# First version of a two-layer graph-attention kernel: software-pipelined over five engines with explicit semaphores, split fp32r projections and a DRAM scratch between layers

A Trainium2 kernel in raw Bass, reviewed for correctness before it was run.

## The reference

~~~python
import numpy as np
import jax
import jax.numpy as jnp
def _softmax(x, axis=-1):
    return jax.nn.softmax(x, axis=axis)
def _gelu(x):
    return jax.nn.gelu(x, approximate=True)
def _silu(x):
    return jax.nn.silu(x)
def _sigmoid(x):
    return jax.nn.sigmoid(x)
def _layernorm(x, axis=-1, eps=1e-05):
    m = jnp.mean(x, axis=axis, keepdims=True)
    v = jnp.var(x, axis=axis, keepdims=True)
    return (x - m) / jnp.sqrt(v + eps)
def _scatter_add(tgt, idx, src, axis=0):
    return tgt.at[idx].add(src)
def _segment_sum(src, seg, n):
    return jax.ops.segment_sum(src, seg, n)
kernel_name = 'mk_adj_resnorm_d2_adj_r2_e02530'
def setup_inputs(seed: int=0):
    np.random.seed(seed)
    _w = jnp.asarray
    def _rec_inputs():
        import jax
        import jax.numpy as jnp
        _gk = jax.random.key(seed)
        x = -0.0001538 + 1 * jax.random.normal(jax.random.fold_in(_gk, 1), (16, 512, 384), jnp.float32)
        _w = (1.0 + jnp.arange(512, dtype=jnp.float32)) ** (-0.5)
        _w = _w / _w.mean()
        _pij = jnp.clip(0.0078125 * _w[:, None] * _w[None, :], 0.0, 1.0)
        _a = jax.random.uniform(jax.random.fold_in(_gk, 2), (16, 512, 512)) < _pij
        _a = jnp.logical_or(_a, jnp.swapaxes(_a, -1, -2))
        _a = jnp.logical_or(_a, jnp.eye(512, dtype=bool))
        _af = _a.astype(jnp.float32)
        _af = _af * jax.random.uniform(jax.random.fold_in(_gk, 3), (16, 512, 512), jnp.float32, 0.05, 4.42607)
        adj = _af
        return (x, adj)
    x, adj = _rec_inputs()
    def _L0_gnn_setup():
        import jax, jax.numpy as jnp
        import numpy as np
        NUM_HEADS = 12
        HIDDEN = 384
        HEAD = HIDDEN // NUM_HEADS
        B, N = (16, 256)
        key = jax.random.key(seed)
        ks = jax.random.split(key, 9)
        s = 0.02
        return {'x': jax.random.normal(ks[0], (B, N, HIDDEN), jnp.float32), 'spatial_encoding': jax.random.normal(ks[1], (B, N, N), jnp.float32), 'edge_encoding': jax.random.normal(ks[2], (B, N, N), jnp.float32), 'Wq': jax.random.normal(ks[3], (HIDDEN, HIDDEN), jnp.float32) * s, 'Wk': jax.random.normal(ks[4], (HIDDEN, HIDDEN), jnp.float32) * s, 'Wv': jax.random.normal(ks[5], (HIDDEN, HIDDEN), jnp.float32) * s, 'bv': jax.random.normal(ks[6], (HIDDEN,), jnp.float32) * s, 'Wo': jax.random.normal(ks[7], (HIDDEN, HIDDEN), jnp.float32) * s, 'bo': jax.random.normal(ks[8], (HIDDEN,), jnp.float32) * s}
    _L0_gnn_all = _L0_gnn_setup()
    _L0_gnn_in = {k: v for k, v in _L0_gnn_all.items() if k in ('Wq', 'Wk', 'Wv', 'bv', 'Wo', 'bo')}
    del _L0_gnn_all
    def _L1_gnn_setup():
        import jax, jax.numpy as jnp
        import numpy as np
        B, N, D, H = (8, 512, 384, 12)
        HD = D // H
        def _split_heads(x):
            b, n, _ = x.shape
            return x.reshape(b, n, H, HD).transpose(0, 2, 1, 3)
        key = jax.random.key(seed)
        ks = jax.random.split(key, 10)
        input_graph = jax.random.normal(ks[0], (B, N, D), dtype=jnp.float32)
        u = jax.random.uniform(ks[1], (B, N, N), dtype=jnp.float32)
        keep = jax.random.uniform(ks[2], (B, N, N)) < 0.15
        adj = jnp.where(keep, u, 0.0)
        s = 1.0 / np.sqrt(D)
        Wq = jax.random.normal(ks[3], (D, D), dtype=jnp.float32) * s
        bq = jnp.zeros((D,), dtype=jnp.float32)
        Wk = jax.random.normal(ks[4], (D, D), dtype=jnp.float32) * s
        bk = jnp.zeros((D,), dtype=jnp.float32)
        Wv = jax.random.normal(ks[5], (D, D), dtype=jnp.float32) * s
        bv = jnp.zeros((D,), dtype=jnp.float32)
        beta = jnp.asarray(0.1, dtype=jnp.float32)
        return {'input_graph': input_graph, 'adj': adj, 'Wq': Wq, 'bq': bq, 'Wk': Wk, 'bk': bk, 'Wv': Wv, 'bv': bv, 'beta': beta}
    _L1_gnn_all = _L1_gnn_setup()
    _L1_gnn_in = {k: v for k, v in _L1_gnn_all.items() if k in ('Wq', 'bq', 'Wk', 'bk', 'Wv', 'bv', 'beta')}
    del _L1_gnn_all
    return {'x': x, 'adj': adj, 'L0_gnn_Wq': _L0_gnn_in['Wq'], 'L0_gnn_Wk': _L0_gnn_in['Wk'], 'L0_gnn_Wv': _L0_gnn_in['Wv'], 'L0_gnn_bv': _L0_gnn_in['bv'], 'L0_gnn_Wo': _L0_gnn_in['Wo'], 'L0_gnn_bo': _L0_gnn_in['bo'], 'L1_gnn_Wq': _L1_gnn_in['Wq'], 'L1_gnn_bq': _L1_gnn_in['bq'], 'L1_gnn_Wk': _L1_gnn_in['Wk'], 'L1_gnn_bk': _L1_gnn_in['bk'], 'L1_gnn_Wv': _L1_gnn_in['Wv'], 'L1_gnn_bv': _L1_gnn_in['bv'], 'L1_gnn_beta': _L1_gnn_in['beta']}
def reference(x, adj, L0_gnn_Wq, L0_gnn_Wk, L0_gnn_Wv, L0_gnn_bv, L0_gnn_Wo, L0_gnn_bo, L1_gnn_Wq, L1_gnn_bq, L1_gnn_Wk, L1_gnn_bk, L1_gnn_Wv, L1_gnn_bv, L1_gnn_beta):
    import jax
    import jax.numpy as jnp
    def _L0_gnn_ref(x, spatial_encoding, edge_encoding, Wq, Wk, Wv, bv, Wo, bo):
        import jax, jax.numpy as jnp
        import numpy as np
        NUM_HEADS = 12
        HIDDEN = 384
        HEAD = HIDDEN // NUM_HEADS
        B, N = (16, 256)
        b, n, h = x.shape
        scale = jnp.asarray(HIDDEN, x.dtype) ** (-0.5)
        q = (x @ Wq.T).reshape(b, n, NUM_HEADS, HEAD)
        k = (x @ Wk.T).reshape(b, n, NUM_HEADS, HEAD)
        v = (x @ Wv.T + bv).reshape(b, n, NUM_HEADS, HEAD)
        bias = (spatial_encoding + edge_encoding)[:, None]
        scores = jnp.einsum('bqhd,bkhd->bhqk', q, k) * scale + bias
        row_nonzero = jnp.any(scores != 0, axis=-1, keepdims=True)
        scores = jnp.where(row_nonzero, scores, -jnp.inf)
        p = jax.nn.softmax(scores, axis=-1)
        p = jnp.nan_to_num(p)
        out = jnp.einsum('bhqk,bkhd->bqhd', p, v).reshape(b, n, h)
        return out @ Wo.T + bo
    def _L1_gnn_ref(input_graph, adj, Wq, bq, Wk, bk, Wv, bv, beta):
        import jax, jax.numpy as jnp
        import numpy as np
        B, N, D, H = (8, 512, 384, 12)
        HD = D // H
        def _split_heads(x):
            b, n, _ = x.shape
            return x.reshape(b, n, H, HD).transpose(0, 2, 1, 3)
        q = _split_heads(input_graph @ Wq + bq)
        k = _split_heads(input_graph @ Wk + bk)
        v = _split_heads(input_graph @ Wv + bv)
        scores = jnp.einsum('bhqd,bhkd->bhqk', q, k) / jnp.sqrt(jnp.asarray(HD, input_graph.dtype))
        adj_e = adj[:, None, :, :]
        scores = scores + beta * adj_e
        scores = jnp.where(adj_e > 0, scores, jnp.asarray(-9000000000000000.0, scores.dtype))
        probs = jax.nn.softmax(scores, axis=-1)
        out = jnp.einsum('bhqk,bhkd->bhqd', probs, v)
        return out.transpose(0, 2, 1, 3).reshape(input_graph.shape[0], input_graph.shape[1], D)
    x = _layernorm(x + _L0_gnn_ref(x, adj, adj, L0_gnn_Wq, L0_gnn_Wk, L0_gnn_Wv, L0_gnn_bv, L0_gnn_Wo, L0_gnn_bo), axis=-1)
    x = _layernorm(x + _L1_gnn_ref(x, adj, L1_gnn_Wq, L1_gnn_bq, L1_gnn_Wk, L1_gnn_bk, L1_gnn_Wv, L1_gnn_bv, L1_gnn_beta), axis=-1)
    return x
_drawn_inputs = setup_inputs
def setup_inputs(seed=0):
    import zlib
    import numpy as np
    out = dict(_drawn_inputs(seed))
    spreads = {'L1_gnn_bq': (0.0, 0.1), 'L1_gnn_bk': (0.0, 0.8), 'L1_gnn_bv': (0.0, 0.1)}
    factors = {'L0_gnn_Wq': 8.0, 'L0_gnn_Wk': 8.0, 'L0_gnn_bv': 4.922}
    for name, (base, spread) in spreads.items():
        noise = np.random.default_rng([zlib.crc32(name.encode()), seed]).standard_normal(out[name].shape)
        drawn = base * np.exp(spread * noise) if base else spread * noise
        out[name] = jnp.asarray(drawn.astype(out[name].dtype))
    for name, factor in factors.items():
        out[name] = (out[name] * factor).astype(out[name].dtype)
    return out
~~~

## The kernel

A first version; none has passed the check yet.

The kernel runs both attention layers with their residual layer norms as 32 units of one graph each. Each unit is a pipeline of 24 (head, query-half) pairs, with scores two pairs ahead and projection, output and norm work slotted in as side jobs. Projections and scores use fp32r hi/lo splits to keep fp32 accuracy; for scores the three products are stacked into one 96-row contraction. All ordering comes from cumulative semaphore counts computed from the layer and graph index, so the same body serves the static edge units and the dynamic loops.

~~~python
from contextlib import ExitStack
import concourse.bass as bass
from concourse import mybir
F32 = mybir.dt.float32
F32R = mybir.dt.float32r
ALU = mybir.AluOpType
ACT = mybir.ActivationFunctionType
P = 128
B, N, D, H = 16, 512, 384, 12
HD = D // H
GH = P // HD
G = H // GH
C = N // P
HALF = N // 2
BLOCKS = 2 * G
PAIRS = GH * BLOCKS
AHEAD = 2
STACK = 3 * HD
RING = 3
MASKED = -9000000000000000.0
LN_EPS = 1e-5
BIG = 3.0e38
DMA = 16
JOBS = {0: ("q", "own", 2), 1: ("k", "own", 2), 2: ("v", "own", 2),
        3: ("n", "post", 0), 4: ("n", "post", 1), 5: ("n", "post", 2), 6: ("n", "post", 3),
        7: ("b", "post", 0), 8: ("b", "post", 1), 9: ("b", "post", 2),
        10: ("w", "post", 0), 11: ("w", "post", 1), 12: ("w", "post", 2), 13: ("w", "post", 3),
        14: ("x", "next", 0), 15: ("x", "next", 1), 16: ("x", "next", 2),
        17: ("q", "next", 0), 18: ("k", "next", 0), 19: ("v", "next", 0),
        20: ("q", "next", 1), 21: ("k", "next", 1), 22: ("v", "next", 1)}
FIRST_JOBS = [("x", 0), ("x", 1), ("x", 2), ("q", 0), ("k", 0), ("v", 0), ("q", 1), ("k", 1), ("v", 1)]
ON_ACT = [p % 2 == 0 or p in (5, 13, 21) for p in range(PAIRS)]
class Unit:
    def __init__(self, layer, graph):
        self.layer, self.graph = layer, graph
    def before(self):
        if self.layer and isinstance(self.graph, int) and self.graph == 0:
            return Unit(0, B - 1)
        return Unit(self.layer, self.graph - 1)
class Signal:
    def __init__(self, sem, layer0, layer1=None):
        self.sem = sem
        self.per = (layer0, layer0 if layer1 is None else layer1)
    def at(self, unit, count):
        return unit.graph * self.per[unit.layer] + (unit.layer * B * self.per[0] + count)
def wait(eng, signal, unit, count):
    value = signal.at(unit, count)
    if not isinstance(value, int) or value > 0:
        eng.wait_ge(signal.sem, value)
def place(p):
    block = p // GH
    return block, block // 2, block % 2, p % GH
def two_layer_graph_attention(nc, x, adj, wq0, wk0, wv0, bv0, wo0, bo0,
                              wq1, bq1, wk1, bk1, wv1, bv1, beta, out):
    with ExitStack() as ctx:
        def sb(name, shape, dt=F32):
            return ctx.enter_context(nc.sbuf_tensor(name, [P] + shape, dt))
        def signal(name, layer0=1, layer1=None):
            return Signal(ctx.enter_context(nc.semaphore(name)), layer0, layer1)
        x1 = nc.dram_tensor("x1_scratch", [B, N, D], F32, kind="Internal").ap()
        ident = sb("ident", [P])
        w_raw = sb("w_raw", [G, D])
        w_hi = sb("w_hi", [3, G, D], F32R)
        w_lo = sb("w_lo", [3, G, D], F32R)
        wo_hi = sb("wo_hi", [G, D], F32R)
        wo_lo = sb("wo_lo", [G, D], F32R)
        bq_col = sb("bq_col", [G])
        bk_col = sb("bk_col", [G])
        bv_row = sb("bv_row", [2, D])
        bo_row = sb("bo_row", [D])
        beta_col = sb("beta_col", [1])
        pow_col = sb("pow_col", [C])
        adj_raw = sb("adj_raw", [C, N])
        bias = sb("bias", [C, N])
        x_in = sb("x_in", [C, D])
        att = x_in
        x_res = sb("x_res", [C, D])
        xT_hi = sb("xT_hi", [G, N], F32R)
        xT_lo = sb("xT_lo", [G, N], F32R)
        q_hi, q_lo = sb("q_hi", [N], F32R), sb("q_lo", [N], F32R)
        k_hi, k_lo = sb("k_hi", [N], F32R), sb("k_lo", [N], F32R)
        q_stack = sb("q_stack", [H, N], F32R)
        k_stack = sb("k_stack", [H, N], F32R)
        v_sb = sb("v_sb", [G, C, P])
        minus_s = sb("minus_s", [2, 2, N])
        probs = sb("probs", [2, 2, N])
        probsT = sb("probsT", [2, GH, C, HALF])
        minus_max = sb("minus_max", [RING, 2, GH])
        sums = sb("sums", [RING, 2, GH])
        zero_row = sb("zero_row", [2, GH])
        rinv = sb("rinv", [C, H])
        oT = sb("oT", [G, N])
        stats = sb("stats", [C, 6])
        mean_var = sb("mean_var", [C, 2])
        var_eps = sb("var_eps", [C])
        rstd = sb("rstd", [C])
        ps_s = ctx.enter_context(nc.psum_tensor("ps_s", [P, 2, N], F32))
        ps_t = ctx.enter_context(nc.psum_tensor("ps_t", [P, 2, 2, C, P], F32))
        ps_o = ctx.enter_context(nc.psum_tensor("ps_o", [P, N], F32))
        ps_job = ctx.enter_context(nc.psum_tensor("ps_job", [P, N], F32))
        setup_loaded = signal("setup_loaded")
        setup_pool = signal("setup_pool")
        setup_scaled = signal("setup_scaled")
        w_loaded = signal("w_loaded")
        w_hi_out, w_lo_out = signal("w_hi_out"), signal("w_lo_out")
        raw_loaded = [signal(f"raw_loaded{i}", DMA) for i in range(2)]
        xin_loaded = signal("xin_loaded", DMA)
        xres_loaded = signal("xres_loaded", DMA)
        stored = signal("stored", DMA)
        q_stacked = [signal(f"q_stacked{g}", 3 * GH * DMA) for g in range(G)]
        k_stacked = [signal(f"k_stacked{g}", 3 * GH * DMA) for g in range(G)]
        scored = signal("scored", 2 * PAIRS)
        maxed = signal("maxed", 2 * PAIRS)
        expd = signal("expd", 2 * PAIRS)
        turned = signal("turned", PAIRS)
        turned_out_act = signal("turned_out_act", sum(ON_ACT))
        turned_out_dve = signal("turned_out_dve", PAIRS - sum(ON_ACT))
        o_ready, o_out = signal("o_ready", BLOCKS), signal("o_out", BLOCKS)
        per_job = {"x": (G, G), "q": (G, G), "k": (G, G), "v": (G, G), "n": (C, C), "b": (G, 0), "w": (C, 0)}
        job_ready = {j: signal(f"{j}_ready", *n) for j, n in per_job.items()}
        job_hi = {j: signal(f"{j}_hi_out", *per_job[j]) for j in "xqkb"}
        summed = signal("summed", C)
        job_out = {j: signal(f"{j}_out", *per_job[j]) for j in "xqkvnb"} | {"w": summed}
        inverted = signal("inverted", BLOCKS)
        inverting = signal("inverting", 4 * BLOCKS, BLOCKS)
        bias_masked = signal("bias_masked", 0, 2)
        bias_out = signal("bias_out", 2)
        stats_out = signal("stats_out", C)
        mean_out = signal("mean_out", C)
        var_out = signal("var_out", 1)
        rstd_out = signal("rstd_out", 1)
        normed = signal("normed", 1)
        bo_added = signal("bo_added", 1, 0)
        waits_carried = signal("waits_carried")
        def nodes(t, unit):
            return t[unit.graph].rearrange("(c p) d -> p c d", p=P)
        def wait_turned_out(eng, unit, p):
            act = sum(ON_ACT[:p % PAIRS + 1]) + p // PAIRS * sum(ON_ACT)
            if ON_ACT[p]:
                wait(eng, turned_out_act, unit, act)
            else:
                wait(eng, turned_out_dve, unit, p + 1 - act)
        def job_at(step, own, post, nxt):
            kind, whose, i = JOBS.get(step, (None, None, None))
            unit = {"own": own, "post": post, "next": nxt, None: None}[whose]
            if unit is None or (kind in "bw" and unit.layer):
                return None
            return kind, unit, i
        def units(eng, body):
            body(Unit(0, 0), None, Unit(0, 1))
            with eng.Fori(1, B - 1) as graph:
                body(Unit(0, graph), Unit(0, graph - 1), Unit(0, graph + 1))
            body(Unit(0, B - 1), Unit(0, B - 2), Unit(1, 0))
            body(Unit(1, 0), Unit(0, B - 1), Unit(1, 1))
            with eng.Fori(1, B - 1) as graph:
                body(Unit(1, graph), Unit(1, graph - 1), Unit(1, graph + 1))
            body(Unit(1, B - 1), Unit(1, B - 2), None)
        LAST = Unit(1, B - 1)
        weights = [(wq0, 0), (wk0, 1), (wv0, 2), (wo0, None), (wq1, 0), (wk1, 1), (wv1, 2)]
        scale = {0: float(D) ** -0.5, 4: float(HD) ** -0.5}
        block = ctx.enter_context(nc.Block())
        @block.sync
        def _(sp):
            def load_weight(i):
                if i:
                    sp.wait_ge(w_lo_out.sem, i)
                sp.dma_start(w_raw[:], weights[i][0].rearrange("(t p) n -> p t n", p=P)).then_inc(w_loaded.sem, DMA)
            def load_adj(unit, half):
                wait(sp, bias_out, unit, half - 1)
                rows = slice(2 * half, 2 * half + 2)
                sp.dma_start(adj_raw[:, rows, :], nodes(adj, unit)[:, rows, :]).then_inc(raw_loaded[half].sem, DMA)
            def load_xin(unit, own, post):
                source = x1 if unit.layer else x
                if own is not None:
                    wait(sp, job_ready["x"], own, G)
                if post is not None and post.layer == 0:
                    wait(sp, job_ready["b"], post, G)
                elif post is not None:
                    wait(sp, summed, post, C)
                sp.dma_start(x_in[:], nodes(source, unit)).then_inc(xin_loaded.sem, DMA)
            def load_xres(unit):
                sp.dma_start(x_res[:], nodes(x1 if unit.layer else x, unit)).then_inc(xres_loaded.sem, DMA)
            def store(post):
                wait(sp, normed, post, 1)
                target = out if post.layer else x1
                sp.dma_start(nodes(target, post), x_res[:]).then_inc(stored.sem, DMA)
                wait(sp, stored, post, DMA)
            def stack(unit, g):
                for kind, stacked, to, hi, lo, rows in (("q", q_stacked, q_stack, q_hi, q_lo, (0, 2, 1)),
                                                        ("k", k_stacked, k_stack, k_hi, k_lo, (0, 1, 2))):
                    wait(sp, job_hi[kind], unit, g + 1)
                    for n, (src, row) in enumerate(zip((hi, hi, lo), rows)):
                        if n == 2:
                            wait(sp, job_out[kind], unit, g + 1)
                        for h in range(GH):
                            sp.dma_start(to[HD * row:HD * row + HD, GH * g + h, :].bitcast(F32),
                                         src[HD * h:HD * h + HD, :].bitcast(F32)).then_inc(stacked[g].sem, DMA)
            def unit(own, post, nxt):
                stack(own, 2)
                if nxt is not None:
                    load_adj(nxt, 0)
                    load_adj(nxt, 1)
                    if nxt.layer != own.layer:
                        for i in range(4, 7):
                            load_weight(i)
                    load_xin(nxt, own, post)
                if post is not None:
                    store(post)
                    load_xres(own)
                if nxt is not None:
                    stack(nxt, 0)
                    stack(nxt, 1)
            first = Unit(0, 0)
            load_xin(first, None, None)
            load_weight(0)
            sp.dma_start(bv_row[:, 0, :], bv0.partition_broadcast(P)).then_inc(setup_loaded.sem, DMA)
            sp.dma_start(bv_row[:, 1, :], bv1.partition_broadcast(P)).then_inc(setup_loaded.sem, DMA)
            sp.dma_start(bo_row[:], bo0.partition_broadcast(P)).then_inc(setup_loaded.sem, DMA)
            sp.dma_start(beta_col[:], beta.partition_broadcast(P)).then_inc(setup_loaded.sem, DMA)
            sp.dma_start(bq_col[:], bq1.rearrange("(g p) -> p g", p=P),
                         allow_slow_non_contiguous=True).then_inc(setup_loaded.sem, DMA)
            sp.dma_start(bk_col[:], bk1.rearrange("(g p) -> p g", p=P),
                         allow_slow_non_contiguous=True).then_inc(setup_loaded.sem, DMA)
            for half in range(2):
                rows = slice(2 * half, 2 * half + 2)
                sp.dma_start(adj_raw[:, rows, :], nodes(adj, first)[:, rows, :]).then_inc(raw_loaded[half].sem, DMA)
            for i in range(1, 4):
                load_weight(i)
            load_xres(first)
            stack(first, 0)
            stack(first, 1)
            units(sp, unit)
            store(LAST)
        @block.gpsimd
        def _(pool):
            pool.memset(ident[:], 0.0).then_inc(setup_pool.sem, 1)
            pool.memset(pow_col[:], -0.5).then_inc(setup_pool.sem, 1)
            pool.wait_ge(setup_pool.sem, 2)
            pool.affine_select(out=ident[:], in_=ident[:], compare_op=ALU.not_equal, fill=1.0, base=0,
                               pattern=[[-1, P]], channel_multiplier=1).then_inc(setup_pool.sem, 1)
            def post_stage(post):
                if post.layer == 0:
                    wait(pool, xres_loaded, post, DMA)
                    pool.tensor_tensor(x_res[:], x_res[:], bo_row[:, None, :].to_broadcast([P, C, D]),
                                       ALU.add).then_inc(bo_added.sem, 1)
                wait(pool, var_out, post, 1)
                pool.tensor_tensor(rstd[:], var_eps[:], pow_col[:], ALU.pow).then_inc(rstd_out.sem, 1)
            pool.wait_ge(setup_loaded.sem, 6 * DMA)
            units(pool, lambda own, post, nxt: post is not None and post_stage(post))
            post_stage(LAST)
        @block.tensor
        def _(pe):
            def products(ps, a, b):
                for n, (s, m) in enumerate(((a[0], b[0]), (a[0], b[1]), (a[1], b[0]))):
                    for t in range(G):
                        mm = pe.matmul(ps, s(t), m(t), start=(n == 0 and t == 0), stop=(n == 2 and t == G - 1))
                return mm
            def cols(tile, *at):
                lead, (a, b) = at[:-1], at[-1]
                return lambda t: tile[(slice(None), *lead, t, slice(a, b))]
            def job(kind, unit, i):
                w = w_hi, w_lo
                xT = xT_hi, xT_lo
                if kind == "x":
                    if i == 0:
                        wait(pe, xin_loaded, unit, DMA)
                    for c in range(C):
                        mm = pe.transpose(ps_job[:, P * c:P * c + P], x_in[:, c, P * i:P * i + P], ident[:])
                elif kind in "qk":
                    m = "qk".index(kind)
                    wait(pe, job_out["x"], unit, G)
                    pe.wait_ge(w_lo_out.sem, 7 if unit.layer else 3)
                    mm = products(ps_job[:], [cols(t, m, (P * i, P * i + P)) for t in w],
                                  [cols(t, (0, N)) for t in xT])
                elif kind == "v":
                    for c in range(C):
                        mm = products(ps_job[:, P * c:P * c + P], [cols(t, (P * c, P * c + P)) for t in xT],
                                      [cols(t, 2, (P * i, P * i + P)) for t in w])
                elif kind == "n":
                    if i == 0:
                        wait(pe, o_out, unit, BLOCKS)
                    for g in range(G):
                        mm = pe.transpose(ps_job[:, P * g:P * g + P], oT[:, g, P * i:P * i + P], ident[:])
                elif kind == "b":
                    if i == 0:
                        wait(pe, job_out["n"], unit, C)
                    for c in range(C):
                        mm = pe.transpose(ps_job[:, P * c:P * c + P], att[:, c, P * i:P * i + P], ident[:])
                elif kind == "w":
                    if i == 0:
                        wait(pe, job_out["b"], unit, G)
                        pe.wait_ge(w_lo_out.sem, 4)
                    mm = products(ps_job[:, 0:D], [cols(t, (P * i, P * i + P)) for t in xT],
                                  [cols(t, (0, D)) for t in (wo_hi, wo_lo)])
                mm.then_inc(job_ready[kind].sem, 1)
            previous = [None]
            def side_job(todo):
                if todo is None:
                    return
                if previous[0] is not None:
                    kind, unit, i = previous[0]
                    wait(pe, job_out[kind], unit, i + 1)
                job(*todo)
                previous[0] = todo
            def score(unit, p):
                _, g, half, h = place(p)
                if p % (2 * GH) == 0:
                    wait(pe, q_stacked[g], unit, 3 * GH * DMA)
                    wait(pe, k_stacked[g], unit, 3 * GH * DMA)
                for c in range(2):
                    wait(pe, maxed, unit, 2 * p + c - 1)
                    q0 = P * (2 * half + c)
                    pe.matmul(ps_s[:, c, :], q_stack[0:STACK, GH * g + h, q0:q0 + P],
                              k_stack[0:STACK, GH * g + h, :], start=True, stop=True).then_inc(scored.sem, 1)
            def turn(unit, p):
                wait_turned_out(pe, unit, p - 2)
                for c in range(2):
                    wait(pe, expd, unit, 2 * p + c + 1)
                    for kc in range(C):
                        mm = pe.transpose(ps_t[:, p % 2, c, kc, :], probs[:, p % 2, c, P * kc:P * kc + P], ident[:])
                mm.then_inc(turned.sem, 1)
            def weigh_values(unit, b):
                g, half = b // 2, b % 2
                if half == 0:
                    wait(pe, job_out["v"], unit, g + 1)
                wait_turned_out(pe, unit, GH * b + GH - 1)
                wait_turned_out(pe, unit, GH * b + GH - 2)
                wait(pe, o_out, unit, b)
                for kc in range(C):
                    for h in range(GH):
                        mm = pe.matmul(ps_o[HD * h:HD * h + HD, HALF * half:HALF * half + HALF],
                                       v_sb[:, g, kc, HD * h:HD * h + HD], probsT[:, b % 2, h, kc, :],
                                       start=(kc == 0), stop=(kc == C - 1))
                mm.then_inc(o_ready.sem, 1)
            def unit(own, post, nxt):
                previous[0] = ("v", own, 1)
                for p in range(PAIRS):
                    ahead = p + AHEAD
                    if ahead < PAIRS:
                        score(own, ahead)
                    elif nxt is not None:
                        score(nxt, ahead - PAIRS)
                    turn(own, p)
                    if p % GH == 1 and p > GH:
                        weigh_values(own, p // GH - 1)
                    elif p == 1 and post is not None:
                        weigh_values(post, BLOCKS - 1)
                    side_job(job_at(p, own, post, nxt))
            pe.wait_ge(setup_pool.sem, 3)
            for kind, i in FIRST_JOBS:
                side_job((kind, Unit(0, 0), i))
            for p in range(AHEAD):
                score(Unit(0, 0), p)
            units(pe, unit)
            weigh_values(LAST, BLOCKS - 1)
            previous[0] = None
            for i in range(C):
                side_job(("n", LAST, i))
        @block.scalar
        def _(act):
            def split_weight(i):
                m = weights[i][1]
                act.wait_ge(w_loaded.sem, DMA * (i + 1))
                if i == 4:
                    wait(act, job_ready["v"], Unit(0, B - 1), G)
                hi = wo_hi[:] if m is None else w_hi[:, m]
                act.activation(hi, w_raw[:], ACT.Copy, scale=scale.get(i, 1.0)).then_inc(w_hi_out.sem, 1)
            def job(kind, unit, i):
                if kind not in job_hi:
                    return
                wait(act, job_ready[kind], unit, i + 1)
                if kind in "qk":
                    stacked = q_stacked if kind == "q" else k_stacked
                    before, g = (unit, i - 1) if i else (unit.before(), G - 1)
                    wait(act, stacked[g], before, 3 * GH * DMA)
                to = {"x": xT_hi[:, i, :], "b": xT_hi[:, i, :], "q": q_hi[:], "k": k_hi[:]}[kind]
                if kind in "qk" and unit.layer:
                    col = (bq_col if kind == "q" else bk_col)[:, i:i + 1]
                    done = act.activation(to, ps_job[:], ACT.Identity, bias=col)
                else:
                    done = act.activation(to, ps_job[:], ACT.Copy)
                done.then_inc(job_hi[kind].sem, 1)
            def exponentials(unit, p):
                b, _, _, h = place(p)
                if p % GH == 0:
                    wait(act, inverted, unit, b - RING + 1)
                wait(act, turned, unit, p - 1)
                for c in range(2):
                    wait(act, maxed, unit, 2 * p + c + 1)
                    act.activation(probs[:, p % 2, c, :], minus_s[:, p % 2, c, :], ACT.Exp,
                                   bias=minus_max[:, b % RING, c, h:h + 1], scale=-1.0,
                                   accum_out=sums[:, b % RING, c, h:h + 1]).then_inc(expd.sem, 1)
            def turned_copy(unit, p):
                b, _, _, h = place(p)
                if p % GH == 0:
                    wait(act, o_ready, unit, b - 1)
                wait(act, turned, unit, p + 1)
                act.activation(probsT[:, b % 2, h].rearrange("p k (c q) -> p c k q", c=2), ps_t[:, p % 2],
                               ACT.Copy).then_inc(turned_out_act.sem, 1)
            def o_copy(unit, b):
                g, half = b // 2, b % 2
                wait(act, o_ready, unit, b + 1)
                if g == 0:
                    wait(act, job_ready["n"], unit.before(), 2 * half + 2)
                cols = slice(HALF * half, HALF * half + HALF)
                act.activation(oT[:, g, cols], ps_o[:, cols], ACT.Copy).then_inc(o_out.sem, 1)
            def unit(own, post, nxt):
                for p in range(PAIRS):
                    ahead = p + AHEAD
                    if ahead < PAIRS:
                        exponentials(own, ahead)
                    elif nxt is not None:
                        exponentials(nxt, ahead - PAIRS)
                    if ON_ACT[p]:
                        turned_copy(own, p)
                    if p % GH == 1 and p > GH:
                        o_copy(own, p // GH - 1)
                    elif p == 1 and post is not None:
                        o_copy(post, BLOCKS - 1)
                    todo = job_at(p, own, post, nxt)
                    if todo is not None:
                        job(*todo)
                    if nxt is not None and nxt.layer != own.layer and p in (5, 7, 9):
                        split_weight(4 + (p - 5) // 2)
            for i in range(4):
                split_weight(i)
            act.wait_ge(setup_scaled.sem, 1)
            for kind, i in FIRST_JOBS:
                job(kind, Unit(0, 0), i)
            for p in range(AHEAD):
                exponentials(Unit(0, 0), p)
            units(act, unit)
            o_copy(LAST, BLOCKS - 1)
        @block.vector
        def _(dve):
            def carry_wait():
                dve.sem_inc(waits_carried.sem, 1)
            def split_weight(i):
                m = weights[i][1]
                dve.wait_ge(w_hi_out.sem, i + 1)
                hi, lo = (wo_hi[:], wo_lo[:]) if m is None else (w_hi[:, m], w_lo[:, m])
                flat = "p t n -> p (t n)"
                dve.scalar_tensor_tensor(lo.rearrange(flat), w_raw[:].rearrange(flat), scale.get(i, 1.0),
                                         hi.bitcast(F32).rearrange(flat), ALU.mult,
                                         ALU.subtract).then_inc(w_lo_out.sem, 1)
            def make_bias(unit, half):
                rows = slice(2 * half, 2 * half + 2)
                raw, to = adj_raw[:, rows, :], bias[:, rows, :]
                wait(dve, raw_loaded[half], unit, DMA)
                if unit.layer == 0:
                    dve.tensor_scalar(to, raw, 2.0, None, ALU.mult).then_inc(bias_out.sem, 1)
                else:
                    dve.tensor_scalar(to, raw, 0.0, MASKED, ALU.is_le, ALU.mult).then_inc(bias_masked.sem, 1)
                    wait(dve, bias_masked, unit, half + 1)
                    dve.scalar_tensor_tensor(to, raw, beta_col[:, 0:1], to, ALU.mult,
                                             ALU.add).then_inc(bias_out.sem, 1)
            def maxima(unit, p):
                b, g, half, h = place(p)
                if p % GH == 0 and g == 0:
                    wait(dve, bias_out, unit, half + 1)
                wait(dve, expd, unit, 2 * p - 2)
                for c in range(2):
                    wait(dve, scored, unit, 2 * p + c + 1)
                    carry_wait()
                    dve.tensor_tensor_reduce(minus_s[:, p % 2, c, :], ps_s[:, c, :], bias[:, 2 * half + c, :],
                                             -1.0, BIG, ALU.add, ALU.min,
                                             minus_max[:, b % RING, c, h:h + 1]).then_inc(maxed.sem, 1)
            def invert(unit, b):
                g, half = b // 2, b % 2
                to = rinv[:, 2 * half:2 * half + 2, GH * g:GH * g + GH]
                wait(dve, expd, unit, 2 * GH * (b + 1))
                s, m = sums[:, b % RING], minus_max[:, b % RING]
                if unit.layer:
                    dve.reciprocal(to, s).then_inc(inverted.sem, 1)
                    return
                dve.reciprocal(to, s).then_inc(inverting.sem, 1)
                dve.tensor_scalar(zero_row[:], s, float(N), None, ALU.is_equal).then_inc(inverting.sem, 1)
                wait(dve, inverting, unit, 4 * b + 2)
                dve.scalar_tensor_tensor(zero_row[:], m, 0.0, zero_row[:], ALU.is_equal,
                                         ALU.mult).then_inc(inverting.sem, 1)
                wait(dve, inverting, unit, 4 * b + 3)
                dve.tensor_scalar(zero_row[:], zero_row[:], -1.0, 1.0, ALU.mult, ALU.add).then_inc(inverting.sem, 1)
                wait(dve, inverting, unit, 4 * b + 4)
                dve.tensor_tensor(to, to, zero_row[:], ALU.mult).then_inc(inverted.sem, 1)
            def turned_copy(unit, p):
                b, _, _, h = place(p)
                if p % GH in (0, 1):
                    wait(dve, o_ready, unit, b - 1)
                wait(dve, turned, unit, p + 1)
                dve.tensor_copy(probsT[:, b % 2, h].rearrange("p k (c q) -> p c k q", c=2),
                                ps_t[:, p % 2]).then_inc(turned_out_dve.sem, 1)
            def row_stats(unit, c):
                wait(dve, summed, unit, c + 1)
                dve.bn_stats(stats[:, c, :], x_res[:, c, :]).then_inc(stats_out.sem, 1)
            def job(kind, unit, i):
                if kind in job_hi:
                    wait(dve, job_hi[kind], unit, i + 1)
                    hi, lo = {"x": (xT_hi[:, i, :], xT_lo[:, i, :]), "b": (xT_hi[:, i, :], xT_lo[:, i, :]),
                              "q": (q_hi[:], q_lo[:]), "k": (k_hi[:], k_lo[:])}[kind]
                    if kind in "qk" and unit.layer:
                        col = (bq_col if kind == "q" else bk_col)[:, i:i + 1]
                        done = dve.scalar_tensor_tensor(lo, ps_job[:], col, hi.bitcast(F32), ALU.add, ALU.subtract)
                    else:
                        done = dve.tensor_tensor(lo, ps_job[:], hi.bitcast(F32), ALU.subtract)
                    done.then_inc(job_out[kind].sem, 1)
                    return
                wait(dve, job_ready[kind], unit, i + 1)
                if kind == "v":
                    row = bv_row[:, unit.layer, None, P * i:P * i + P].to_broadcast([P, C, P])
                    dve.tensor_tensor(v_sb[:, i], ps_job[:].rearrange("p (c d) -> p c d", c=C), row,
                                      ALU.add).then_inc(job_out["v"].sem, 1)
                elif kind == "n":
                    if i == 0:
                        wait(dve, inverted, unit, BLOCKS)
                    dve.tensor_tensor(att[:, i, :].rearrange("p (h d) -> p h d", h=H),
                                      ps_job[:, 0:D].rearrange("p (h d) -> p h d", h=H),
                                      rinv[:, i, :, None].to_broadcast([P, H, HD]),
                                      ALU.mult).then_inc(job_out["n"].sem, 1)
                    if unit.layer:
                        if i == 0:
                            wait(dve, xres_loaded, unit, DMA)
                        wait(dve, job_out["n"], unit, i + 1)
                        dve.tensor_tensor(x_res[:, i, :], att[:, i, :], x_res[:, i, :],
                                          ALU.add).then_inc(summed.sem, 1)
                        row_stats(unit, i)
                elif kind == "w":
                    if i == 0:
                        wait(dve, bo_added, unit, 1)
                    dve.tensor_tensor(x_res[:, i, :], ps_job[:, 0:D], x_res[:, i, :], ALU.add)\
                        .then_inc(summed.sem, 1)
                    row_stats(unit, i)
            def layer_norm_mean(unit):
                for c in range(C):
                    if c == 0:
                        wait(dve, stats_out, unit, C)
                        carry_wait()
                    dve.bn_aggr(mean_var[:, c, :], stats[:, c, :]).then_inc(mean_out.sem, 1)
                wait(dve, mean_out, unit, C)
                dve.tensor_scalar(var_eps[:], mean_var[:, :, 1], LN_EPS, None, ALU.add).then_inc(var_out.sem, 1)
            def layer_norm(unit):
                wait(dve, rstd_out, unit, 1)
                for c in range(C):
                    done = dve.tensor_scalar(x_res[:, c, :], x_res[:, c, :], mean_var[:, c, 0:1], rstd[:, c:c + 1],
                                             ALU.subtract, ALU.mult)
                done.then_inc(normed.sem, 1)
            def unit(own, post, nxt):
                for p in range(PAIRS):
                    todo = job_at(p - 1, own, post, nxt) if p else None
                    if todo is not None:
                        job(*todo)
                    ahead = p + AHEAD
                    if ahead < PAIRS:
                        maxima(own, ahead)
                    elif nxt is not None:
                        maxima(nxt, ahead - PAIRS)
                    if not ON_ACT[p]:
                        turned_copy(own, p)
                    if p % GH == 3 and p > GH:
                        invert(own, p // GH - 1)
                    elif p == 3 and post is not None:
                        invert(post, BLOCKS - 1)
                    if post is not None:
                        last = 7 if post.layer else 14
                        if p == last:
                            layer_norm_mean(post)
                        if p == last + 1:
                            layer_norm(post)
                    if nxt is not None:
                        if p == 18:
                            make_bias(nxt, 0)
                        if p == 22:
                            make_bias(nxt, 1)
                        if nxt.layer != own.layer and p in (6, 8, 10):
                            split_weight(4 + (p - 6) // 2)
            dve.wait_ge(setup_loaded.sem, 6 * DMA)
            dve.tensor_scalar(bq_col[:], bq_col[:], scale[4], None, ALU.mult).then_inc(setup_scaled.sem, 1)
            for i in range(4):
                split_weight(i)
            make_bias(Unit(0, 0), 0)
            make_bias(Unit(0, 0), 1)
            for kind, i in FIRST_JOBS:
                job(kind, Unit(0, 0), i)
            for p in range(AHEAD):
                maxima(Unit(0, 0), p)
            units(dve, unit)
            invert(LAST, BLOCKS - 1)
            for i in range(C):
                job("n", LAST, i)
            layer_norm_mean(LAST)
            layer_norm(LAST)
_INS = ["x", "adj", "L0_gnn_Wq", "L0_gnn_Wk", "L0_gnn_Wv", "L0_gnn_bv", "L0_gnn_Wo", "L0_gnn_bo",
        "L1_gnn_Wq", "L1_gnn_bq", "L1_gnn_Wk", "L1_gnn_bk", "L1_gnn_Wv", "L1_gnn_bv", "L1_gnn_beta"]
_TRANSPOSED = ("L0_gnn_Wq", "L0_gnn_Wk", "L0_gnn_Wv", "L0_gnn_Wo")
def kernel(**inputs):
    import numpy as _np
    import concourse.bacc as _bacc
    from concourse import mybir as _mybir
    from concourse.bass_utils import run_bass_kernel_spmd as _run
    nc = _bacc.Bacc("TRN2", target_bir_lowering=False, num_devices=1)
    arrays, args = {}, []
    for name in _INS:
        a = _np.asarray(inputs[name])
        if name in _TRANSPOSED:
            a = a.T
        a = _np.ascontiguousarray(a.reshape(1) if a.ndim == 0 else a)
        arrays[f"in_{name}_dram"] = a
        args.append(nc.dram_tensor(f"in_{name}_dram", a.shape, _mybir.dt.from_np(a.dtype), kind="ExternalInput").ap())
    o = nc.dram_tensor("out_0_dram", (B, N, D), F32, kind="ExternalOutput").ap()
    two_layer_graph_attention(nc, *args, o)
    r = _run(nc, [arrays], core_ids=[0])
    return r.results[0]["out_0_dram"]
~~~

## The check

The check is the build for the chip, then a run in the instruction-level simulator with its race detector on. The run must end, and the outputs must be finite and agree with the reference within bounds. The ways it can end:

A. it passes
B. a data race: two accesses to the same memory (SBUF, PSUM or DRAM) that nothing orders, a PSUM bank conflict among them
C. a semaphore race: a wait that different increments can meet, or an increment or clear that is not ordered with a wait and can change what the wait sees
D. deadlock or hang: instructions wait on each other for ever, whether the build finds the cycle, the simulator stops, or the run times out
E. NaN or inf turns up in an output or on the way
F. wrong values: finite, but they differ from the reference by more than the check allows
G. a read of memory that was never written or still holds another tile's data, or an access out of bounds
H. the build refuses the kernel: no space, an operand or instruction that the hardware rules do not allow, or a check of the builder such as low-precision accumulation
I. the chip stops the program with an error

## The review, before the run

**Capacity.** The SBUF tensors sum to about 206,960 bytes per partition. The Trainium skill's SBUF page gives about 208 KiB (212,992) usable, so this fits with roughly 6 KB left. PSUM is exactly 8 banks: `ps_s` 2, `ps_t` 4, `ps_o` 1, `ps_job` 1. There are about 54 semaphores, the largest value being 32 × 192 = 6144.

**`ps_s`.** Score (p,c) waits `maxed` at 2p+c-1, which is the reduce of (p-1,c). DVE reads after `scored` at 2p+c+1. The two c values lie in separate banks. Safe.

**`ps_t`, `probs`, `minus_s`.** `turn(p)` waits for the copy of p-2. For p = -2 and -1, `wait_turned_out` gives the previous unit's counts (15 ACT and 9 DVE copies per unit). `probs` is rewritten after `turned` p-1, and `minus_s` after `expd` 2p-2. All are two-deep and match.

**`probsT`.** `weigh_values` waits only for pairs 4b+3 (always DVE) and 4b+2 (always ACT). Pair 4b+1 precedes one of these on its own engine. DVE's copy of 4b+3 in odd blocks has no `o_ready` wait. It waits for `turned` p+1, which PE raises after weighing block b-2, so it is ordered.

**`ps_o`, `oT`.** PE waits `o_out` b before writing the bank again. Four heads start groups in four different quadrants. `o_copy` with g = 0 waits for 2 or 4 of the preceding unit's `n` jobs.

**`ps_job`.** ACT reads, DVE waits `job_hi`, and PE waits `job_out` of the previous job. The tail sets `previous[0] = None`, but the last earlier reader (DVE step 7) precedes `turned_out_dve` for pair 23, which PE waits for.

**Statistics ring.** `invert(b)` runs at DVE step 4b+7. Slot b is rewritten by `maxima` at step 4b+10, and by ACT after `inverted` b-RING+1. Six blocks over a ring of three stay aligned across units. `inverting` rises by four per layer-0 block and matches waits 4b+2 to 4b+4.

**`x_in` as `att`.** DVE writes it after `job_ready["n"]`, which PE raises after the own-unit x transposes. The reload waits for `job_ready["b"]` in layer 0 and `summed` in layer 1. The unit (1,0), whose post is (0,15), takes the layer-0 branch correctly.

**`xT`, `q_stack`, `v_sb`, weights.** Each overwrite follows a PE job issued after the last reader. For example, q next 0 is at step 17, when scores have reached pair 19. ACT waits for the earlier stack DMAs before reusing `q_hi`. Layer-1 weights wait for v of (0,15).

**Bias.** Half 0 is rebuilt at step 18, after pair 19's reduce; half 1 at step 22, after pair 23's. Both reads are also closed by `scored`, which waits on `maxed`.

**Same-engine dependences.** DVE waits between dependent norm and inversion steps. It never waits on `setup_scaled` itself, but ACT does, and `job_hi` carries that order back. Only the last of four norm operations raises `normed`, which relies on in-order DVE completion.

**Deadlock.** PE step p needs DVE's job at the start of step p, which needs ACT step p-1, which needs PE step p-1. SP passes `load_xin` after PE step 9, `store` after DVE step 15, and `stack(nxt, 0)` after step 18. ACT's q job at step 20 needs only those. No cycle found.

**DMA semaphores.** Every wait is for the full count of the transfers in flight, and the next transfer is issued behind those waits. `x1` is stored and waited for before any load of the same graph.

**Numerics.** Stack rows (0,2,1) against (0,1,2) give hi·hi + lo·hi + hi·lo. Scales, `bq`, doubled adjacency, masking and eps match the reference. Every row has a diagonal entry.

**Least trust.** The build. `q_stack` is fp32r for the matmul but filled by DMA through `.bitcast(F32)`. The code also leans on the positional `tensor_tensor_reduce`, `pow` on GpSimd, and register-valued waits behind `carry_wait`. The bitcast avoids a casting DMA, which the skill's DMA page restricts to the GpSimd queue, so it looks considered.

A 65%, B 7%, C 2%, D 4%, E 2%, F 5%, G 2%, H 12%, I 1%

Forecast: A

## The result

The version passed the check.

## Why

The check covered the build, the end of the run, the race detector and the values, and all passed. No run leaves a wait out, so every slip named below is read from the code and marked not run.

**Stacked scores.** One 96-row contraction needs twelve DMAs into `q_stack` and twelve into `k_stack` per head group.
- PE waits for `3 * GH * DMA` = 192 on each semaphore.
- A later unit's DMAs cannot fill that count early. ACT rewrites `q_hi` or `k_hi` only after `wait(act, stacked[g], before, 3 * GH * DMA)`, and `stack` waits for the new `job_hi`.
- Row orders `(0, 2, 1)` and `(0, 1, 2)` pair hi·hi, lo·hi and hi·lo. Equal orders would give hi·hi twice and lo·lo (not run).

**`x_in` doubling as `att`.**
- DVE writes `att` for the previous unit after `job_ready["n"]`. PE raises that after its transposes of the current unit's `x_in`.
- The reload waits for `job_ready["b"]` when the earlier unit is in layer 0, and for `summed` when it is in layer 1.
- The branch tests `post.layer`, not the layer of the unit being loaded. At the layer change the two differ: while unit (1,0) runs, `post` is (0,15). Branching on the loaded unit's layer would have chosen `summed`. That comes after the `b` transposes and is still safe, but later (not run).

**`ps_o`.** Four accumulation groups, one per head, are open at once in one bank, because `kc` is the outer loop.
- The Trainium skill's page "PSUM — Partial Sum Buffer" says a starting matmul clears the written bits per bank and per 32-partition quadrant. `ps_o[HD * h:HD * h + HD, ...]` gives each head its own quadrant, since `HD` is 32.
- The two query halves share the bank, but `wait(pe, o_out, unit, b)` keeps one block there at a time.
- - Two groups sharing a quadrant, each with its own starting matmul, would no longer be independent (not run).

**`probsT`.** `weigh_values` waits on two pairs of four. These suffice because 4b+2 is always copied by ACT and 4b+3 always by DVE. Pair 4b+1 comes earlier on one of the two engines, and pair 4b is always an earlier ACT copy. `turn` gives a second cover: each `turn(unit, p)` waits for the copy of p-2, so PE has waited for all four copies before it weighs a block, except at the tail, where pairs 22 and 23 have only the waits in `weigh_values`. An `ON_ACT` list that put 4b+2 and 4b+3 on one engine would therefore lean on the waits in `turn` for the other engine's copies (not run).

**Shared job bank.** PE waits for `job_out` of `previous[0]` before reusing `ps_job`. Each unit starts with `("v", own, 1)`, which is the job at step 22 of the unit before or, for the first unit, the last of `FIRST_JOBS`. DVE runs `job_at(p - 1)`, so step 22 is served at p = 23. A job at step 23 would never be served by DVE (not run).

**`rinv` and `oT` across units.**
- The `n` jobs at steps 3 to 6 read the previous unit's data. DVE serves them at steps 4 to 7.
- `invert(own, 0)` runs at step 7, after the job in that step.
- `o_copy` for block 0 waits for two `n` jobs and for block 1 waits for four.

**Counts.** `Signal.at` uses one formula for static and register graph indices. With 15 ACT copies and 9 DVE copies per unit, `wait_turned_out` at p = -2 and p = -1 yields zero of the current unit, which means all of the previous one.

**Not settled.** The pass does not show which waits are redundant, what `carry_wait()` prevents, or the margin on values. The zeroing branch of `invert` is not expected to meet a row to zero: every row has a diagonal entry of at least 0.05, so its scores could all be zero only by exact cancellation.

## On a chip

The simulator pass leaves open how fp32r products, the `pow` on GpSimd and the ScalarE exponential round on silicon, and whether the hi/lo split keeps its margin there. It also leaves open orders that depend on one engine finishing in program order, such as `normed` raised by only the last of four operations. This rests on the code; no chip run is shown.

## The review in hindsight

The forecast was right. What decided it was tracing most of the reused buffers to their last readers and finding a line or an engine order for each. Examples are `ps_job` at the tail, the `probsT` copies without an `o_ready` wait, and `x_in` reused as `att` at the change of layer. The review also counted the `ON_ACT` split and the memory, and its sum of about 206,960 bytes agrees with the declarations.

It placed least trust in the build and gave that 12%. The doubts were the bitcast DMA into an fp32r tile, the positional `tensor_tensor_reduce`, `pow` on GpSimd and the register-valued waits. No line of the kernel can close these, so leaving them as a remainder was sound; the build accepted all of them.

There are gaps in coverage. The review never traced `rinv`, which `invert(own, 0)` rewrites in the same DVE step that serves the last `n` job of the previous unit. It did not follow GpSimd's in-place add to `x_res` or its write of `rstd`. It also did not say that no score wait can be met by a later unit's stack DMAs because `q_hi` and `k_hi` are guarded by the earlier stack counts; it stated the general form and, separately, that ACT waits before reusing `q_hi`. All three hold, so the forecast did not suffer.

## What to carry to other kernels

In a hand-synchronised pipeline over several units, check each reused buffer at the unit boundary: find its last reader in the old unit, its first writer in the new one, and the wait, chain of waits or explicit drain between them. Engine order alone does not cover a VectorE read of what VectorE has just written. Where one wait stands for several producers, list which engine runs each producer and confirm that every engine is covered. When accumulation groups that each have their own starting matmul are open together in one PSUM bank, check that they lie in different 32-partition quadrants.
